# Later FFN input tiles turned by 32×32 vector transposes and SBUF-to-SBUF DMAs, with a new token-block layout for the turned tiles

A Trainium2 kernel in raw Bass for eight cores, reviewed for correctness before it was run.

## The reference

~~~python
import numpy as np
import jax
import jax.numpy as jnp
def _softmax(x, axis=-1):
    return jax.nn.softmax(x, axis=axis)
def _gelu(x):
    return jax.nn.gelu(x, approximate=True)
def _silu(x):
    return jax.nn.silu(x)
def _sigmoid(x):
    return jax.nn.sigmoid(x)
def _layernorm(x, axis=-1, eps=1e-5):
    m = jnp.mean(x, axis=axis, keepdims=True)
    v = jnp.var(x, axis=axis, keepdims=True)
    return (x - m) / jnp.sqrt(v + eps)
def _scatter_add(tgt, idx, src, axis=0):
    return tgt.at[idx].add(src)
def _segment_sum(src, seg, n):
    return jax.ops.segment_sum(src, seg, n)
kernel_name = 'mk_seq_preln_d1_jaxref_1024_c8040d'
def setup_inputs(seed: int = 0):
    np.random.seed(seed)
    _w = jnp.asarray
    def _L0_attn_setup():
        import jax, jax.numpy as jnp
        import numpy as np
        HEAD = 8
        BLOCK = 64
        D_MODEL = 1024
        key = jax.random.key(seed)
        ks = jax.random.split(key, 9)
        d = D_MODEL
        s = 0.02
        return {'src': jax.random.normal(ks[0], (4, 4096, d), dtype=jnp.float32), 'Wq': jax.random.normal(ks[1], (d, d), dtype=jnp.float32) * s, 'bq': jax.random.normal(ks[2], (d,), dtype=jnp.float32) * s, 'Wk': jax.random.normal(ks[3], (d, d), dtype=jnp.float32) * s, 'bk': jax.random.normal(ks[4], (d,), dtype=jnp.float32) * s, 'Wv': jax.random.normal(ks[5], (d, d), dtype=jnp.float32) * s, 'bv': jax.random.normal(ks[6], (d,), dtype=jnp.float32) * s, 'Wo': jax.random.normal(ks[7], (d, d), dtype=jnp.float32) * s, 'bo': jax.random.normal(ks[8], (d,), dtype=jnp.float32) * s}
    _L0_attn_in = _L0_attn_setup()
    def _L0_ffn_setup():
        import jax, jax.numpy as jnp
        import numpy as np
        import math
        BETA = 0.9
        THRESHOLD = 1.0
        NUM_STEPS = 5
        ALPHA = 2.0
        @jax.custom_vjp
        def spike_fn(u):
            return (u > 0).astype(u.dtype)
        def _spike_fwd(u):
            return (spike_fn(u), u)
        def _spike_bwd(u, g):
            s = jnp.pi / 2.0 * ALPHA * u
            return (g * (ALPHA / 2.0) / (1.0 + s * s),)
        spike_fn.defvjp(_spike_fwd, _spike_bwd)
        key = jax.random.key(seed)
        k1, k2, k3 = jax.random.split(key, 3)
        n_embd = 1024
        x = jax.random.normal(k1, (4, 2048, n_embd), dtype=jnp.float32)
        W_fc = jax.random.normal(k2, (4 * n_embd, n_embd), dtype=jnp.float32) / math.sqrt(n_embd)
        W_proj = jax.random.normal(k3, (n_embd, 4 * n_embd), dtype=jnp.float32) / math.sqrt(4 * n_embd)
        return {'x': x, 'W_fc': W_fc, 'W_proj': W_proj}
    _L0_ffn_in = _L0_ffn_setup()
    _d = {
        "L0_attn_src": _L0_attn_in["src"],
        "L0_attn_Wq": _L0_attn_in["Wq"],
        "L0_attn_bq": _L0_attn_in["bq"],
        "L0_attn_Wk": _L0_attn_in["Wk"],
        "L0_attn_bk": _L0_attn_in["bk"],
        "L0_attn_Wv": _L0_attn_in["Wv"],
        "L0_attn_bv": _L0_attn_in["bv"],
        "L0_attn_Wo": _L0_attn_in["Wo"],
        "L0_attn_bo": _L0_attn_in["bo"],
        "L0_ffn_W_fc": _L0_ffn_in["W_fc"],
        "L0_ffn_W_proj": _L0_ffn_in["W_proj"],
    }
    _x0 = _d["L0_attn_src"]
    _d["L0_attn_src"] = jax.random.normal(jax.random.fold_in(jax.random.key(seed), 1), (8, 2048, 1024), dtype=_x0.dtype)
    del _x0
    return _d
def reference(L0_attn_src, L0_attn_Wq, L0_attn_bq, L0_attn_Wk, L0_attn_bk, L0_attn_Wv, L0_attn_bv, L0_attn_Wo, L0_attn_bo, L0_ffn_W_fc, L0_ffn_W_proj):
    def _L0_attn_ref(src, Wq, bq, Wk, bk, Wv, bv, Wo, bo):
        import jax, jax.numpy as jnp
        import numpy as np
        HEAD = 8
        BLOCK = 64
        D_MODEL = 1024
        B, S, D = src.shape
        H, bs = (HEAD, BLOCK)
        dk = D // H
        nb = S // bs
        q = (src @ Wq + bq).reshape(B, nb, bs, H, dk)
        k = (src @ Wk + bk).reshape(B, nb, bs, H, dk)
        v = (src @ Wv + bv).reshape(B, nb, bs, H, dk)
        scores = jnp.einsum('bnqhd,bnkhd->bhnqk', q, k) * dk ** (-0.5)
        probs = jax.nn.softmax(scores, axis=-1)
        out = jnp.einsum('bhnqk,bnkhd->bnqhd', probs, v).reshape(B, S, D)
        return out @ Wo + bo
    def _L0_ffn_ref(x, W_fc, W_proj):
        import jax, jax.numpy as jnp
        import numpy as np
        import math
        BETA = 0.9
        THRESHOLD = 1.0
        NUM_STEPS = 5
        ALPHA = 2.0
        @jax.custom_vjp
        def spike_fn(u):
            return (u > 0).astype(u.dtype)
        def _spike_fwd(u):
            return (spike_fn(u), u)
        def _spike_bwd(u, g):
            s = jnp.pi / 2.0 * ALPHA * u
            return (g * (ALPHA / 2.0) / (1.0 + s * s),)
        spike_fn.defvjp(_spike_fwd, _spike_bwd)
        h = jnp.square(jax.nn.relu(jnp.einsum('bsd,fd->bsf', x, W_fc)))
        y = jnp.einsum('bsf,df->bsd', h, W_proj)
        def step(mem, _):
            reset = jax.lax.stop_gradient(spike_fn(mem - THRESHOLD))
            mem_new = BETA * mem + y - reset * THRESHOLD
            spk = spike_fn(mem_new - THRESHOLD)
            return (mem_new, spk)
        mem0 = jnp.zeros_like(y)
        _, spks = jax.lax.scan(step, mem0, None, length=NUM_STEPS)
        return jnp.sum(spks, axis=0) / NUM_STEPS
    x = L0_attn_src
    x = x + _L0_attn_ref(_layernorm(x, axis=-1), L0_attn_Wq, L0_attn_bq, L0_attn_Wk, L0_attn_bk, L0_attn_Wv, L0_attn_bv, L0_attn_Wo, L0_attn_bo)
    x = x + _L0_ffn_ref(_layernorm(x, axis=-1), L0_ffn_W_fc, L0_ffn_W_proj)
    return x
~~~

## The kernel before

This version passed the check below.

~~~python
from contextlib import ExitStack
import numpy as np
import concourse.bass as bass
import concourse.mybir as mybir
from concourse.bass_utils import run_bass_kernel_spmd
F32 = mybir.dt.float32
BF16 = mybir.dt.bfloat16
ALU = mybir.AluOpType
AX = mybir.AxisListType
ACT = mybir.ActivationFunctionType
T = 2048
D = 1024
F = 4096
DKS = float(128 ** (-0.5))
EPS = 1e-5
BETA = 0.9
THRESHOLD = 1.0
NUM_STEPS = 5
def spikes(y):
    f = np.float32
    mem, total = f(0.0), 0
    for _ in range(NUM_STEPS):
        reset = f(THRESHOLD) if mem - f(THRESHOLD) > 0 else f(0.0)
        mem = f(f(f(BETA) * mem) + y) - reset
        total += bool(mem - f(THRESHOLD) > 0)
    return total
def spike_levels():
    levels = []
    for k in range(1, NUM_STEPS + 1):
        lo, hi = np.float32(0.0), np.float32(4.0)
        while np.nextafter(lo, hi) < hi:
            mid = np.float32((np.float64(lo) + np.float64(hi)) / 2)
            if spikes(mid) >= k:
                hi = mid
            else:
                lo = mid
        levels.append(float(lo))
    return levels
def qk_keys(p, heads=range(8)):
    return [(kind, p, h) for h in heads for kind in "qk"]
def v_keys(p):
    return [("v", p, tt, half) for half in range(2) for tt in range(4)]
EARLY_UP = 21
def block_keys(b):
    if b == -1:
        return qk_keys(0)
    if b == 0:
        return qk_keys(1, range(4)) + v_keys(0) + qk_keys(1, range(4, 8)) + v_keys(1)
    if b < 3:
        return qk_keys(b + 1) + v_keys(b + 1)
    return [("up", 0, fc) for fc in range(EARLY_UP)]
def turn_p_head(b, s):
    h = (s - (11 if b == 0 else 3)) // 2
    return h if b >= 0 and s % 2 == 1 and 0 <= h < 8 else None
def values_head(b, s):
    return turn_p_head(b, s - 3)
HALVED = 3
WARM = 28
def main_order():
    keys = []
    for b in range(-1, 4):
        keys += block_keys(b)
        if b >= 0:
            keys += [("o", b, tt, half) for tt in range(4) for half in range(2)]
    keys += [("up", 0, fc) for fc in range(EARLY_UP, 32)]
    for t in range(1, 4):
        keys += [("up", t, fc) for fc in range(32)]
    return {k: n for n, k in enumerate(keys)}
LN_STATS, LN_RSTD, LN_SCALE = 0, 1, 2
def ln_unit(b, s, step):
    first, apart = {-1: (3, 3), 0: (14, 4)}.get(b, (2, 4))
    n, rest = divmod(s - first - step, apart)
    return 4 * (b + 2) + n if b <= 2 and rest == 0 and 0 <= n < 4 else None
def ln_turn(b, s):
    return ln_unit(b, s, 3 if b == -1 else 4)
LAST = [(2, 0, 512), (2, 512, 512), (3, 0, 512), (3, 512, 256), (3, 768, 256)]
def turn_order():
    keys = [("x", 0)]
    for b in range(-1, 4):
        for s in range(len(block_keys(b))):
            if (i := ln_turn(b, s)) is not None:
                keys.append(("x", i))
            if (h := turn_p_head(b, s)) is not None:
                keys.append(("pt", b, h))
    keys += [("x", i) for i in range(20, 32)]
    return {k: n for n, k in enumerate(keys)}
def build_nc():
    nc = bass.Bass("TRN2", target_bir_lowering=False)
    x_h = nc.dram_tensor("x", [T, D], F32, kind="ExternalInput").ap()
    wq_h = nc.dram_tensor("Wq", [8, 128, 1024], F32, kind="ExternalInput").ap()
    wk_h = nc.dram_tensor("Wk", [8, 128, 1024], F32, kind="ExternalInput").ap()
    wv_h = nc.dram_tensor("Wv", [2, 128, 4096], F32, kind="ExternalInput").ap()
    wo_h = nc.dram_tensor("Wo", [128, 8192], F32, kind="ExternalInput").ap()
    bias_h = nc.dram_tensor("bqkv", [128, 24], F32, kind="ExternalInput").ap()
    bo_h = nc.dram_tensor("bo", [D], F32, kind="ExternalInput").ap()
    w1_h = nc.dram_tensor("Wfc", [8, 128, 4096], F32, kind="ExternalInput").ap()
    w2_h = nc.dram_tensor("Wpr", [8, 128, 4096], F32, kind="ExternalInput").ap()
    out_h = nc.dram_tensor("out", [T, D], F32, kind="ExternalOutput").ap()
    x2_h = nc.dram_tensor("x2", [T, D], F32, kind="Internal").ap()
    ctx = ExitStack()
    e = ctx.enter_context
    base = (nc.sbuf_base + 63) // 64 * 64
    def at(name, offset, cols, dtype):
        return nc.alloc_sbuf_tensor_at(name, [128, cols], dtype, offset=base + offset)
    W1A, WQ, WK, WV, WO = 0, 49152, 65536, 81920, 98304
    WORK = 114688
    wq_sb = at("wq_sb", WQ, 8192, BF16)
    wk_sb = at("wk_sb", WK, 8192, BF16)
    wv_sb = at("wv_sb", WV, 8192, BF16)
    wo_sb = at("wo_sb", WO, 8192, BF16)
    xnt = [at(f"xnt_{i}", WORK + 8192 * i, 4096, BF16) for i in range(2)]
    q_sb = at("q_sb", WORK + 16384, 4096, BF16)
    k_sb = at("k_sb", WORK + 24576, 4096, BF16)
    V_AT, ATTN_AT = WORK + 32768, WORK + 40960
    v_sb = at("v_sb", V_AT, 4096, BF16)
    attn_sb = at("attn_sb", ATTN_AT, 4096, BF16)
    p_sb = [at(f"p_sb_{i}", WORK + 57344 + 512 * i, 256, BF16) for i in range(8)]
    bo_sb = at("bo_sb", WORK + 61440, 1024, F32)
    h_sb = [at(f"h_sb_{i}", WORK + 1024 * i, 512, BF16) for i in range(32)]
    xn2t = [at("xn2t_0", WORK + 49152, 4096, BF16), at("xn2t_1", WORK + 57344, 4096, BF16)]
    w1_at = [W1A + 8192 * i for i in range(6)] + [WQ, WQ + 8192]
    w2_at = [WK, WK + 8192, WV, WV + 8192, V_AT, ATTN_AT, WO, WO + 8192]
    w1_sb = [at(f"w1_sb_{i}", a, 4096, BF16) for i, a in enumerate(w1_at)]
    w2_sb = [at(f"w2_sb_{i}", a, 4096, BF16) for i, a in enumerate(w2_at)]
    xs = [at(f"xs_{i}", W1A + 32768 + 4096 * i, 1024, F32) for i in range(4)]
    xl = [at(f"xl_{i}", WORK + 65536 + 4096 * i, 1024, F32) for i in range(2)]
    xr = [at(f"xr_{i}", WORK + 73728 + 4096 * i, 1024, F32) for i in range(4)]
    xn = [at(f"xn_{i}", WORK + 90112 + 2048 * i, 1024, BF16) for i in range(2)]
    e_sb = [at(f"e_sb_{i}", WORK + 94208 + 1024 * i, 256, F32) for i in range(2)]
    pt_sb = [at(f"pt_sb_{i}", WORK + 96256 + 512 * i, 256, BF16) for i in range(2)]
    acc_sb = at("acc_sb", WORK + 94208, 1024, BF16)
    SMALL = WORK + 97280
    ident = at("ident", SMALL, 128, BF16)
    bias_sb = at("bias_sb", SMALL + 256, 24, F32)
    bqs_sb = at("bqs_sb", SMALL + 352, 8, F32)
    eps_sb = at("eps_sb", SMALL + 384, 1, F32)
    stat = [at(f"stat_{i}", SMALL + 416 + 64 * i, 12, F32) for i in range(2)]
    mv = [at(f"mv_{i}", SMALL + 544 + 32 * i, 2, F32) for i in range(2)]
    lnv = [at(f"lnv_{i}", SMALL + 608 + 32 * i, 1, F32) for i in range(2)]
    rstd = [at(f"rstd_{i}", SMALL + 672 + 32 * i, 1, F32) for i in range(2)]
    nmax = at("nmax", SMALL + 736, 4, F32)
    ssum = at("ssum", SMALL + 768, 4, F32)
    rsum = at("rsum", SMALL + 800, 4, F32)
    table_sb = at("table_sb", SMALL + 832, 1, F32)
    ps_m = [e(nc.psum_tensor(f"ps_m{i}", [128, 512], F32)) for i in range(3)]
    ps_t = e(nc.psum_tensor("ps_t", [128, 1024], BF16))
    ps_y = [e(nc.psum_tensor(f"ps_y{i}", [128, 1024], F32)) for i in range(2)]
    ps_s = [ps_y[0][:, 0:512], ps_y[0][:, 512:1024]]
    ps_v = ps_y[1]
    ps_x = [None] + [y.bitcast(BF16) for y in (ps_y[0][:, 512:1024], ps_v[:, 0:512], ps_v[:, 512:1024])]
    def sem(name):
        return e(nc.semaphore(name))
    ld_xr = [sem(f"ld_xr{i}") for i in range(4)]
    ld_xs = [sem(f"ld_xs{i}") for i in range(4)]
    ld_xl = [sem(f"ld_xl{i}") for i in range(2)]
    ld_bias, ld_bo, ld_wo = sem("ld_bias"), sem("ld_bo"), sem("ld_wo")
    ld_wq = [sem(f"ld_wq{i}") for i in range(8)]
    ld_wk = [sem(f"ld_wk{i}") for i in range(8)]
    ld_wv = [sem(f"ld_wv{i}") for i in range(2)]
    ld_w1 = [sem(f"ld_w1{i}") for i in range(8)]
    ld_w2 = [sem(f"ld_w2{i}") for i in range(8)]
    st_x2 = [sem(f"st_x2{i}") for i in range(4)]
    st_out = [sem(f"st_out{i}") for i in range(4)]
    st_last = sem("st_last")
    full_m = [sem(f"full_m{i}") for i in range(3)]
    free_m = [sem(f"free_m{i}") for i in range(3)]
    full_t, free_t = sem("full_t"), sem("free_t")
    full_x, free_x = sem("full_x"), sem("free_x")
    full_s, free_s = sem("full_s"), sem("free_s")
    full_v, free_v = sem("full_v"), sem("free_v")
    full_y, free_y = sem("full_y"), sem("free_y")
    ac_ln, ac_rstd, ac_exp = sem("ac_ln"), sem("ac_rstd"), sem("ac_exp")
    ve_var, ve_xn, ve_p, ve_sq = sem("ve_var"), sem("ve_xn"), sem("ve_p"), sem("ve_sq")
    ve_bqs, ve_eps, ve_out = sem("ve_bqs"), sem("ve_eps"), sem("ve_out")
    ve_c = sem("ve_c")
    gp_id, ve_zero = sem("gp_id"), sem("ve_zero")
    main_no = main_order()
    turn_no = turn_order()
    levels = spike_levels()
    def bank(key):
        return ps_m[main_no[key] % 3]
    def filled(key):
        return full_m[main_no[key] % 3], main_no[key] // 3 + 1
    def emptied(key):
        return free_m[main_no[key] % 3], main_no[key] // 3 + 1
    def last_bank(piece):
        tt, first, n = piece
        return ps_m[0][:, 0:n] if piece == LAST[-1] else ps_y[tt % 2][:, first:first + n]
    def ln_source(i):
        if i < 4:
            return xr[i], (ld_xr[i], 16)
        if i < 8:
            return xs[i - 4], (ld_xs[i - 4], 16)
        return xl[i % 2], (ld_xl[i % 2], 16 * ((i - 8) // 2 + 1))
    def turned(i):
        return (full_x, i) if 1 <= i <= 3 else (full_t, turn_no[("x", i)] + 1)
    def turned_copied(i):
        return (free_x, i) if 1 <= i <= 3 else (free_t, turn_no[("x", i)] + 1)
    def turn_bank(i):
        return ps_x[i] if 1 <= i <= 3 else ps_t[:]
    def ln_target(i):
        return xnt[i // 4 % 2] if i < 16 else xn2t[i // 4 % 2]
    def tensor_program(E):
        def turn_free(key):
            if turn_no[key] > 0:
                E.wait_ge(free_t, turn_no[key])
        def turn_x(i):
            E.wait_ge(ve_xn, i + 1)
            if i == 0:
                E.wait_ge(gp_id, 2)
            if i == 0 or i > 3:
                turn_free(("x", i))
            for c in range(8):
                m = E.transpose(turn_bank(i)[:, c * 128:(c + 1) * 128],
                                xn[i % 2][:, c * 128:(c + 1) * 128], ident[:])
            m.then_inc(turned(i)[0], 1)
        def main_free(key):
            if main_no[key] >= 3:
                E.wait_ge(free_m[main_no[key] % 3], main_no[key] // 3)
        def q_or_k(key):
            kind, p, h = key
            w_sb, loaded = (wq_sb, ld_wq) if kind == "q" else (wk_sb, ld_wk)
            if h == 0 and kind == "q":
                E.wait_ge(*turned_copied(4 * p + 3))
            if p == 0:
                E.wait_ge(loaded[h], 16)
            main_free(key)
            for c in range(8):
                k0 = h * 1024 + c * 128
                m = E.matmul(bank(key)[:], w_sb[:, k0:k0 + 128],
                             xnt[p % 2][:, c * 512:(c + 1) * 512],
                             start=(c == 0), stop=(c == 7))
            m.then_inc(filled(key)[0], 1)
        def q_or_k_half(key, half):
            kind, _, h = key
            w_sb, loaded = (wq_sb, ld_wq) if kind == "q" else (wk_sb, ld_wk)
            if half == 0:
                E.wait_ge(loaded[h], 16)
            if key == ("q", 0, 0):
                E.wait_ge(*turned_copied(2 * half))
                E.wait_ge(*turned_copied(2 * half + 1))
            for c in range(8):
                k0 = h * 1024 + c * 128
                t0 = c * 512 + half * 256
                m = E.matmul(bank(key)[:, half * 256:(half + 1) * 256], w_sb[:, k0:k0 + 128],
                             xnt[0][:, t0:t0 + 256], start=(c == 0), stop=(c == 7))
            return m
        def v_group(key):
            _, p, tt, half = key
            if p == 0:
                E.wait_ge(ld_wv[half], 16)
            main_free(key)
            for c in range(8):
                k0 = half * 4096 + c * 512
                m = E.matmul(bank(key)[:],
                             xnt[p % 2][:, c * 512 + tt * 128:c * 512 + (tt + 1) * 128],
                             wv_sb[:, k0:k0 + 512], start=(c == 0), stop=(c == 7))
            m.then_inc(filled(key)[0], 1)
        def o_group(key):
            _, p, tt, half = key
            if tt == 0 and half == 0:
                E.wait_ge(free_v, 8 * p + 8)
                if p == 0:
                    E.wait_ge(ld_wo, 16)
            main_free(key)
            for h in range(8):
                k0 = h * 1024 + half * 512
                m = E.matmul(bank(key)[:], attn_sb[:, h * 512 + tt * 128:h * 512 + (tt + 1) * 128],
                             wo_sb[:, k0:k0 + 512], start=(h == 0), stop=(h == 7))
            m.then_inc(filled(key)[0], 1)
        def up_group(key):
            _, t, fc = key
            if fc == 0:
                E.wait_ge(*turned_copied(16 + 4 * t + 3))
            if t == 0 and fc % 4 == 0:
                E.wait_ge(ld_w1[fc // 4], 16)
            main_free(key)
            for c in range(8):
                k0 = (fc % 4) * 1024 + c * 128
                m = E.matmul(bank(key)[:], w1_sb[fc // 4][:, k0:k0 + 128],
                             xn2t[t % 2][:, c * 512:(c + 1) * 512],
                             start=(c == 0), stop=(c == 7))
            m.then_inc(filled(key)[0], 1)
        def main(key):
            if key[0] in "qk":
                q_or_k(key)
            elif key[0] == "v":
                v_group(key)
            elif key[0] == "o":
                o_group(key)
            else:
                up_group(key)
        def scores(p, h):
            n = 8 * p + h
            E.wait_ge(*emptied(("q", p, h)))
            E.wait_ge(*emptied(("k", p, h)))
            if n >= 2:
                E.wait_ge(free_s, n - 1)
            for bl in range(8):
                m = E.matmul(
                    ps_s[n % 2][(bl // 4) * 64:(bl // 4) * 64 + 64,
                                (bl % 4) * 64:(bl % 4) * 64 + 64],
                    q_sb[:, h * 512 + bl * 64:h * 512 + (bl + 1) * 64],
                    k_sb[:, h * 512 + bl * 64:h * 512 + (bl + 1) * 64],
                    start=True, stop=True)
            m.then_inc(full_s, 1)
        def turn_p(p, h):
            E.wait_ge(ve_p, 8 * p + h + 1)
            turn_free(("pt", p, h))
            for i in range(2):
                m = E.transpose(ps_t[:, i * 128:(i + 1) * 128],
                                p_sb[h][:, i * 128:(i + 1) * 128], ident[:])
            m.then_inc(full_t, 1)
        def values(p, h):
            n = 8 * p + h
            E.wait_ge(free_t, turn_no[("pt", p, h)] + 1)
            if h % 4 == 0:
                E.wait_ge(*emptied(("v", p, 3, h // 4)))
            if n > 0:
                E.wait_ge(free_v, n)
            for bl in range(8):
                kb = (bl % 2) * 64
                p0 = (bl % 4) // 2 * 128 + (bl // 4) * 64
                o0 = (bl % 2) * 512 + (bl // 2) * 64
                v0 = (bl // 2) * 1024 + h * 128
                m = E.matmul(ps_v[:, o0:o0 + 64], v_sb[kb:kb + 64, v0:v0 + 128],
                             pt_sb[h % 2][kb:kb + 64, p0:p0 + 64], start=True, stop=True)
            m.then_inc(full_v, 1)
        def y_free(t, tt):
            n = 4 * t + tt
            if n == 0:
                E.wait_ge(free_s, 32)
            elif n == 1:
                E.wait_ge(free_v, 32)
            else:
                E.wait_ge(free_y, n - 1)
        def down_step(out, t, tt, fc, first, n):
            if tt == 0 and first == 0:
                E.wait_ge(ve_sq, 32 * t + fc + 1)
                if t == 0 and fc % 4 == 0:
                    E.wait_ge(ld_w2[fc // 4], 16)
            k0 = (fc % 4) * 1024 + first
            return E.matmul(out,
                            h_sb[fc][:, tt * 128:(tt + 1) * 128],
                            w2_sb[fc // 4][:, k0:k0 + n], start=(fc == 0), stop=(fc == 31))
        E.wait_ge(ve_zero, 1)
        for _ in range(WARM):
            E.matmul(ps_m[2][:], attn_sb[:, 0:128], attn_sb[:, 0:512], start=True, stop=True)
        turn_x(0)
        turn_x(1)
        for s, key in enumerate(block_keys(-1)[:HALVED]):
            q_or_k_half(key, 0)
            if s < 2:
                turn_x(2 + s)
        for b in range(-1, 4):
            for s, key in enumerate(block_keys(b)):
                if (i := ln_turn(b, s)) is not None:
                    turn_x(i)
                if b >= 0 and s % 2 == 0 and s < 16:
                    scores(b, s // 2)
                if (h := turn_p_head(b, s)) is not None:
                    turn_p(b, h)
                if (h := values_head(b, s)) is not None:
                    values(b, h)
                if b == -1 and s < HALVED:
                    q_or_k_half(key, 1).then_inc(filled(key)[0], 1)
                else:
                    main(key)
            if b >= 0:
                for tt in range(4):
                    for half in range(2):
                        main(("o", b, tt, half))
        for fc in range(EARLY_UP, 32):
            main(("up", 0, fc))
        for t in range(4):
            if t > 0:
                for fc in range(32):
                    main(("up", t, fc))
            for tt in range(4):
                y_free(t, tt)
                if t == 3 and tt >= 2:
                    for piece in (piece for piece in LAST if piece[0] == tt):
                        if piece == LAST[-1]:
                            E.wait_ge(free_m[0], sum(n % 3 == 0 for n in main_no.values()))
                        for fc in range(32):
                            m = down_step(last_bank(piece), t, tt, fc, *piece[1:])
                        m.then_inc(full_y, 1)
                    continue
                for fc in range(32):
                    if t < 3 and tt in (1, 2) and fc % 16 == 0:
                        turn_x(16 + 4 * (t + 1) + 2 * (tt - 1) + fc // 16)
                    for half in range(2):
                        m = down_step(ps_y[tt % 2][:, half * 512:(half + 1) * 512],
                                      t, tt, fc, half * 512, 512)
                m.then_inc(full_y, 1)
    def scalar_program(E):
        def ln_rstd(i):
            E.wait_ge(ve_var, i + 1)
            E.activation(lnv[i % 2][:], mv[i % 2][:, 1:2], ACT.Ln,
                         bias=eps_sb[:, 0:1]).then_inc(ac_ln, 1)
            E.wait_ge(ac_ln, i + 1)
            E.activation(rstd[i % 2][:], lnv[i % 2][:], ACT.Exp, scale=-0.5).then_inc(ac_rstd, 1)
        def turn_copy(i):
            E.wait_ge(*turned(i))
            dst = ln_target(i)[:].rearrange("p (c t) -> p c t", c=8)
            E.copy(dst[:, :, (i % 4) * 128:(i % 4 + 1) * 128],
                   turn_bank(i).rearrange("p (c t) -> p c t", c=8)).then_inc(turned_copied(i)[0], 1)
        def main(key):
            E.wait_ge(*filled(key))
            if key[0] == "q":
                h = key[2]
                if key == ("q", 0, 0):
                    E.wait_ge(ve_bqs, 1)
                    E.wait_ge(ld_bias, 16)
                m = E.activation(q_sb[:, h * 512:(h + 1) * 512], bank(key)[:], ACT.Identity,
                                 bias=bqs_sb[:, h:h + 1], scale=DKS)
            elif key[0] == "k":
                h = key[2]
                m = E.activation(k_sb[:, h * 512:(h + 1) * 512], bank(key)[:], ACT.Identity,
                                 bias=bias_sb[:, 8 + h:9 + h])
            else:
                m = E.activation(h_sb[key[2]][:], bank(key)[:], ACT.Relu)
            m.then_inc(emptied(key)[0], 1)
        def exps(p, h):
            n = 8 * p + h
            E.wait_ge(free_s, n + 1)
            E.activation(e_sb[n % 2][:], e_sb[n % 2][:], ACT.Exp).then_inc(ac_exp, 1)
        def store_x2(p, tt):
            for half in range(2):
                E.wait_ge(*emptied(("o", p, tt, half)))
            j = 4 * p + tt
            E.dma_start(out=x2_h[j * 128:(j + 1) * 128, :], in_=xr[tt][:]).then_inc(st_x2[tt], 16)
        def value_copy(p, h):
            E.wait_ge(full_v, 8 * p + h + 1)
            src = bass.AP(ps_v[:].tensor, 0, [[1024, 128], [512, 2], [64, 4], [1, 64]])
            dst = bass.AP(attn_sb[:].tensor, h * 512, [[4096, 128], [64, 2], [128, 4], [1, 64]])
            E.activation(dst, src, ACT.Identity,
                         bias=bias_sb[:, 16 + h:17 + h]).then_inc(free_v, 1)
        E.dma_start(out=bias_sb[:], in_=bias_h).then_inc(ld_bias, 16)
        E.wait_ge(ve_eps, 1)
        E.activation(table_sb[:], eps_sb[:], ACT.Ln)
        ln_rstd(0)
        ln_rstd(1)
        turn_copy(0)
        turn_copy(1)
        ln_rstd(2)
        ln_rstd(3)
        turn_copy(2)
        turn_copy(3)
        for b in range(-1, 4):
            for s, key in enumerate(block_keys(b)):
                if (i := ln_turn(b, s)) is not None:
                    turn_copy(i)
                if (h := values_head(b, s)) is not None:
                    value_copy(b, h)
                if b == -1 and (i := ln_unit(b, s, LN_RSTD)) is not None:
                    ln_rstd(i)
                if key[0] != "v":
                    main(key)
                if b >= 0 and s % 2 == 0 and s < 16:
                    exps(b, s // 2)
                if b >= 0 and (i := ln_unit(b, s, LN_RSTD)) is not None:
                    ln_rstd(i)
            if b >= 0:
                for tt in range(4):
                    store_x2(b, tt)
        for fc in range(EARLY_UP, 32):
            main(("up", 0, fc))
        for t in range(4):
            if t > 0:
                for fc in range(32):
                    main(("up", t, fc))
            if t < 3:
                i = 20 + 4 * t
                ln_rstd(i)
                ln_rstd(i + 1)
                turn_copy(i)
                ln_rstd(i + 2)
                turn_copy(i + 1)
                ln_rstd(i + 3)
                turn_copy(i + 2)
                turn_copy(i + 3)
    def vector_program(E):
        steps = 0
        def chained(instruction):
            nonlocal steps
            steps += 1
            instruction.then_inc(ve_c, 1)
            return steps
        def ln_stats(i):
            src, loaded = ln_source(i)
            E.wait_ge(*loaded)
            chained(E.bn_stats(stat[i % 2][:, 0:6], src[:, 0:512]))
            n = chained(E.bn_stats(stat[i % 2][:, 6:12], src[:, 512:1024]))
            E.wait_ge(ve_c, n)
            E.bn_aggr(mv[i % 2][:], stat[i % 2][:]).then_inc(ve_var, 1)
        def ln_scale(i):
            src, _ = ln_source(i)
            E.wait_ge(ac_rstd, i + 1)
            if i >= 2:
                E.wait_ge(*turned(i - 2))
            E.tensor_scalar(xn[i % 2][:], src[:], mv[i % 2][:, 0:1], rstd[i % 2][:, 0:1],
                            ALU.subtract, ALU.mult).then_inc(ve_xn, 1)
        def softmax_shift(p, h):
            n = 8 * p + h
            s4 = ps_s[n % 2][:, 0:256].rearrange("p (g k) -> p g k", g=4)
            E.wait_ge(full_s, n + 1)
            c = chained(E.tensor_reduce(nmax[:], s4, AX.X, ALU.max, negate=True))
            E.wait_ge(ve_c, c)
            E.tensor_tensor(e_sb[n % 2][:].rearrange("p (g k) -> p g k", g=4), s4,
                            nmax[:].unsqueeze(2).broadcast_to([128, 4, 64]),
                            ALU.add).then_inc(free_s, 1)
        def softmax_scale(p, h):
            n = 8 * p + h
            e4 = e_sb[n % 2][:].rearrange("p (g k) -> p g k", g=4)
            E.wait_ge(ac_exp, n + 1)
            c = chained(E.tensor_reduce(ssum[:], e4, AX.X, ALU.add))
            E.wait_ge(ve_c, c)
            c = chained(E.reciprocal(rsum[:], ssum[:]))
            E.wait_ge(ve_c, c)
            E.tensor_tensor(p_sb[h][:].rearrange("p (g k) -> p g k", g=4), e4,
                            rsum[:].unsqueeze(2).broadcast_to([128, 4, 64]),
                            ALU.mult).then_inc(ve_p, 1)
        def p_copy(p, h):
            E.wait_ge(full_t, turn_no[("pt", p, h)] + 1)
            E.tensor_copy(pt_sb[h % 2][:], ps_t[:, 0:256]).then_inc(free_t, 1)
        def v_copy(key):
            _, p, tt, half = key
            E.wait_ge(*filled(key))
            v0 = tt * 1024 + half * 512
            E.tensor_copy(v_sb[:, v0:v0 + 512], bank(key)[:]).then_inc(emptied(key)[0], 1)
        def add_bo(p, tt):
            E.wait_ge(ld_xr[tt], 16 * (p + 1))
            if p == 0 and tt == 0:
                E.wait_ge(ld_bo, 16)
            return chained(E.tensor_tensor(xr[tt][:], xr[tt][:], bo_sb[:], ALU.add))
        def o_add(p, tt, added):
            E.wait_ge(ve_c, added)
            for half in range(2):
                key = ("o", p, tt, half)
                hs = slice(half * 512, (half + 1) * 512)
                E.wait_ge(*filled(key))
                E.tensor_tensor(xr[tt][:, hs], bank(key)[:], xr[tt][:, hs],
                                ALU.add).then_inc(emptied(key)[0], 1)
        def square(t, fc):
            E.wait_ge(*emptied(("up", t, fc)))
            E.tensor_tensor(h_sb[fc][:], h_sb[fc][:], h_sb[fc][:], ALU.mult).then_inc(ve_sq, 1)
        def spike_count(y, acc, x, before, last):
            if before > 0:
                E.wait_ge(ve_out, before)
            c = chained(E.tensor_single_scalar(acc, y, levels[0], ALU.is_gt))
            for level in levels[1:]:
                E.wait_ge(ve_c, c)
                m = E.scalar_tensor_tensor(acc, y, level, acc, ALU.is_gt, ALU.add)
                if level != levels[-1]:
                    c = chained(m)
            m.then_inc(free_y, 1)
            E.wait_ge(free_y, last)
            E.scalar_tensor_tensor(x, acc, 1.0 / NUM_STEPS, x, ALU.mult,
                                   ALU.add).then_inc(ve_out, 1)
        def outputs(t, tt):
            n = 4 * t + tt
            E.wait_ge(full_y, n + 1)
            E.wait_ge(ld_xr[tt], 16 * (5 + t))
            spike_count(ps_y[tt % 2][:], acc_sb[:], xr[tt][:], n, n + 1)
        E.memset(eps_sb[:], EPS).then_inc(ve_eps, 1)
        E.memset(attn_sb[:, 0:512], 0.0).then_inc(ve_zero, 1)
        ln_stats(0)
        ln_stats(1)
        ln_scale(0)
        ln_scale(1)
        ln_stats(2)
        ln_stats(3)
        ln_scale(2)
        ln_scale(3)
        E.wait_ge(ld_bias, 16)
        E.tensor_single_scalar(bqs_sb[:], bias_sb[:, 0:8], DKS, ALU.mult).then_inc(ve_bqs, 1)
        for b in range(-1, 4):
            keys = block_keys(b)
            added = {}
            for s, key in enumerate(keys):
                if b >= 0 and s % 2 == 0 and s < 16:
                    softmax_shift(b, s // 2)
                if (h := turn_p_head(b, s)) is not None:
                    p_copy(b, h)
                if b >= 0 and s % 2 == 1 and s < 16:
                    softmax_scale(b, s // 2)
                if (i := ln_unit(b, s, LN_SCALE)) is not None:
                    ln_scale(i)
                if (i := ln_unit(b, s, LN_STATS)) is not None:
                    ln_stats(i)
                if key[0] == "v":
                    v_copy(key)
                if b == 3 and s > 0:
                    square(0, s - 1)
                if b >= 0 and s >= len(keys) - 4:
                    tt = s - (len(keys) - 4)
                    added[tt] = add_bo(b, tt)
            if b == 3:
                square(0, EARLY_UP - 1)
            if b >= 0:
                for tt in range(4):
                    o_add(b, tt, added[tt])
        for fc in range(EARLY_UP, 32):
            square(0, fc)
        for t in range(4):
            if t > 0:
                outputs(t - 1, 3)
                for fc in range(32):
                    square(t, fc)
            if t < 3:
                i = 20 + 4 * t
                ln_stats(i)
                ln_stats(i + 1)
                ln_scale(i)
                ln_scale(i + 1)
                ln_stats(i + 2)
                outputs(t, 0)
                ln_scale(i + 2)
                ln_stats(i + 3)
                ln_scale(i + 3)
            else:
                outputs(t, 0)
            outputs(t, 1)
            if t < 3:
                outputs(t, 2)
        for n, (tt, first, cols) in enumerate(LAST):
            cs = slice(first, first + cols)
            E.wait_ge(full_y, 15 + n)
            E.wait_ge(ld_xr[tt], 16 * 8)
            spike_count(last_bank((tt, first, cols)), acc_sb[:, cs], xr[tt][:, cs],
                        max(14, 13 + n if n < 4 else 16), 15 + n)
    def gpsimd_program(E):
        def w_load(dst, src, done):
            E.dma_start(out=dst, in_=src).then_inc(done, 16)
        def store_out(t, tt):
            j = 4 * t + tt
            E.wait_ge(ve_out, j + 1)
            E.dma_start(out=out_h[j * 128:(j + 1) * 128, :], in_=xr[tt][:]).then_inc(st_out[tt], 16)
        def w1_load(i):
            w_load(w1_sb[i][:], w1_h[i], ld_w1[i])
        def w2_load(i):
            w_load(w2_sb[i][:], w2_h[i], ld_w2[i])
        E.iota(ident[:], [[1, 128]], base=0, channel_multiplier=-1,
               allow_small_or_imprecise_dtypes=True).then_inc(gp_id, 1)
        E.wait_ge(gp_id, 1)
        E.tensor_single_scalar(ident[:], ident[:], 0.0, ALU.is_equal).then_inc(gp_id, 1)
        E.wait_ge(ld_xr[0], 16)
        for h in range(8):
            hs = slice(h * 1024, (h + 1) * 1024)
            if h >= 2:
                E.wait_ge(ld_wq[h - 2], 16)
            w_load(wq_sb[:, hs], wq_h[h], ld_wq[h])
            if h >= 2:
                E.wait_ge(ld_wk[h - 2], 16)
            w_load(wk_sb[:, hs], wk_h[h], ld_wk[h])
        for half in range(2):
            E.wait_ge(ld_wk[6 + half], 16)
            w_load(wv_sb[:, half * 4096:(half + 1) * 4096], wv_h[half], ld_wv[half])
        E.wait_ge(*filled(("v", 0, 0, 0)))
        w_load(wo_sb[:], wo_h, ld_wo)
        for i in range(6):
            E.wait_ge(*filled(("v", i // 2 + 1, 0, 0) if i % 2 else ("q", i // 2 + 1, 4)))
            w1_load(i)
        E.wait_ge(*filled(("q", 3, 7)))
        w1_load(6)
        w1_load(7)
        E.wait_ge(*filled(("k", 3, 7)))
        w2_load(0)
        w2_load(1)
        E.wait_ge(*filled(("v", 3, 3, 1)))
        w2_load(2)
        w2_load(3)
        E.wait_ge(full_v, 32)
        w2_load(4)
        E.wait_ge(*filled(("o", 3, 3, 1)))
        w2_load(5)
        w2_load(6)
        w2_load(7)
        for t in range(3):
            for tt in range(4):
                store_out(t, tt)
    def sync_program(E):
        def rows(src, j):
            return src[j * 128:(j + 1) * 128, :]
        def xl_load(i):
            src = rows(x_h, i) if i < 16 else rows(x2_h, i - 16)
            if i >= 10:
                E.wait_ge(ve_xn, i - 1)
            if i >= 16:
                E.wait_ge(st_x2[i % 4], 16 * ((i - 16) // 4 + 1))
            E.dma_start(out=xl[i % 2][:], in_=src).then_inc(ld_xl[i % 2], 16)
        def xr_load(k, tt):
            src = rows(x_h, 4 * k + tt) if k < 4 else rows(x2_h, 4 * (k - 4) + tt)
            if 0 < k < 5:
                E.wait_ge(st_x2[tt], 16 * k)
            elif k > 4:
                E.wait_ge(st_out[tt], 16 * (k - 4))
            E.dma_start(out=xr[tt][:], in_=src).then_inc(ld_xr[tt], 16)
        for tt in range(4):
            xr_load(0, tt)
        for i in range(4):
            E.wait_ge(ld_wk[i], 16)
            E.dma_start(out=xs[i][:], in_=rows(x_h, 4 + i)).then_inc(ld_xs[i], 16)
        E.wait_ge(ld_wv[1], 16)
        E.dma_start(out=bo_sb[:], in_=bass.AP(bo_h.tensor, 0, [[0, 128], [1, 1024]])).then_inc(ld_bo, 16)
        xl_load(8)
        xl_load(9)
        for b in range(3):
            for i in (4 * b + 10, 4 * b + 11):
                xl_load(i)
            if b > 0:
                for tt in range(4):
                    xr_load(b, tt)
            for i in (4 * b + 12, 4 * b + 13):
                xl_load(i)
        for tt in range(4):
            xr_load(3, tt)
        for t in range(4):
            if 0 < t < 3:
                for i in (4 * t + 20, 4 * t + 21):
                    xl_load(i)
            for tt in range(4):
                xr_load(4 + t, tt)
            if t < 3:
                for i in (4 * t + 22, 4 * t + 23):
                    xl_load(i)
        for tt in range(2):
            E.wait_ge(ve_out, 13 + tt)
            E.dma_start(out=rows(out_h, 12 + tt), in_=xr[tt][:]).then_inc(st_last, 16)
        for n, (tt, first, cols) in enumerate(LAST):
            cs = slice(first, first + cols)
            E.wait_ge(ve_out, 15 + n)
            E.dma_start(out=rows(out_h, 12 + tt)[:, cs], in_=xr[tt][:, cs]).then_inc(st_last, 16)
        for tt in range(4):
            E.wait_ge(st_out[tt], 16 * 3)
        E.wait_ge(st_last, 16 * 7)
    with nc.Block() as block:
        @block.tensor
        def _(E):
            tensor_program(E)
        @block.vector
        def _(E):
            vector_program(E)
        @block.scalar
        def _(E):
            scalar_program(E)
        @block.gpsimd
        def _(E):
            gpsimd_program(E)
        @block.sync
        def _(E):
            sync_program(E)
    ctx.close()
    return nc
_NC_CACHE = None
def get_nc():
    global _NC_CACHE
    if _NC_CACHE is None:
        _NC_CACHE = build_nc()
    return _NC_CACHE
def kernel(L0_attn_src, L0_attn_Wq, L0_attn_bq, L0_attn_Wk, L0_attn_bk,
           L0_attn_Wv, L0_attn_bv, L0_attn_Wo, L0_attn_bo,
           L0_ffn_W_fc, L0_ffn_W_proj):
    nc = get_nc()
    def f32(a):
        return np.asarray(a, dtype=np.float32)
    def whole(a):
        return np.ascontiguousarray(a)
    x = f32(L0_attn_src)
    def by_head(w):
        return whole(f32(w).reshape(8, 128, 8, 128).transpose(2, 1, 0, 3).reshape(8, 128, 1024))
    wv = f32(L0_attn_Wv).reshape(8, 128, 2, 512).transpose(2, 1, 0, 3).reshape(2, 128, 4096)
    wo = f32(L0_attn_Wo).reshape(8, 128, 1024).transpose(1, 0, 2).reshape(128, 8192)
    bias = np.stack([f32(b).reshape(8, 128) for b in (L0_attn_bq, L0_attn_bk, L0_attn_bv)])
    w1 = f32(L0_ffn_W_fc).reshape(8, 4, 128, 8, 128).transpose(0, 4, 1, 3, 2).reshape(8, 128, 4096)
    w2 = f32(L0_ffn_W_proj).reshape(1024, 8, 4, 128).transpose(1, 3, 2, 0).reshape(8, 128, 4096)
    common = {
        "Wq": by_head(L0_attn_Wq),
        "Wk": by_head(L0_attn_Wk),
        "Wv": whole(wv),
        "Wo": whole(wo),
        "bqkv": whole(bias.transpose(2, 0, 1).reshape(128, 24)),
        "bo": whole(f32(L0_attn_bo)),
        "Wfc": whole(w1),
        "Wpr": whole(w2),
    }
    in_maps = [dict(common, x=whole(x[c])) for c in range(8)]
    res = run_bass_kernel_spmd(nc, in_maps, core_ids=list(range(8)))
    return np.stack([res.results[c]["out"] for c in range(8)], axis=0)
~~~

## The change

The normalised activations of FFN token tiles 1 to 3 (`i` from 20 to 31) are no longer transposed on TensorE between the down-projection matmuls. VectorE transposes 32×32 blocks into `blk`. Sixteen DMAs per tile then move the blocks to their partitions in `xn2t`, and a permuted row load makes the pieces contiguous. Turned tiles change to the layout (token block, channel chunk, token), so ScalarE's copies out of PSUM become contiguous and matmuls read tokens through a strided view. `xn2t` becomes a single buffer, and the freed space holds `blk`.

~~~diff
--- before.py
+++ after.py
@@ -72,8 +72,9 @@
     n, rest = divmod(s - first - step, apart)
     return 4 * (b + 2) + n if b <= 2 and rest == 0 and 0 <= n < 4 else None
 def ln_turn(b, s):
     return ln_unit(b, s, 3 if b == -1 else 4)
+BY_DMA = 20
 LAST = [(2, 0, 512), (2, 512, 512), (3, 0, 512), (3, 512, 256), (3, 768, 256)]
 def turn_order():
     keys = [("x", 0)]
     for b in range(-1, 4):
@@ -81,9 +82,8 @@
             if (i := ln_turn(b, s)) is not None:
                 keys.append(("x", i))
             if (h := turn_p_head(b, s)) is not None:
                 keys.append(("pt", b, h))
-    keys += [("x", i) for i in range(20, 32)]
     return {k: n for n, k in enumerate(keys)}
 def build_nc():
     nc = bass.Bass("TRN2", target_bir_lowering=False)
     x_h = nc.dram_tensor("x", [T, D], F32, kind="ExternalInput").ap()
@@ -116,9 +116,10 @@
     attn_sb = at("attn_sb", ATTN_AT, 4096, BF16)
     p_sb = [at(f"p_sb_{i}", WORK + 57344 + 512 * i, 256, BF16) for i in range(8)]
     bo_sb = at("bo_sb", WORK + 61440, 1024, F32)
     h_sb = [at(f"h_sb_{i}", WORK + 1024 * i, 512, BF16) for i in range(32)]
-    xn2t = [at("xn2t_0", WORK + 49152, 4096, BF16), at("xn2t_1", WORK + 57344, 4096, BF16)]
+    xn2t = at("xn2t", WORK + 49152, 4096, BF16)
+    blk = at("blk", WORK + 57344, 4096, BF16)
     w1_at = [W1A + 8192 * i for i in range(6)] + [WQ, WQ + 8192]
     w2_at = [WK, WK + 8192, WV, WV + 8192, V_AT, ATTN_AT, WO, WO + 8192]
     w1_sb = [at(f"w1_sb_{i}", a, 4096, BF16) for i, a in enumerate(w1_at)]
     w2_sb = [at(f"w2_sb_{i}", a, 4096, BF16) for i, a in enumerate(w2_at)]
@@ -165,8 +166,10 @@
     full_m = [sem(f"full_m{i}") for i in range(3)]
     free_m = [sem(f"free_m{i}") for i in range(3)]
     full_t, free_t = sem("full_t"), sem("free_t")
     full_x, free_x = sem("full_x"), sem("free_x")
+    ve_blk = sem("ve_blk")
+    ld_turn = sem("ld_turn")
     full_s, free_s = sem("full_s"), sem("free_s")
     full_v, free_v = sem("full_v"), sem("free_v")
     full_y, free_y = sem("full_y"), sem("free_y")
     ac_ln, ac_rstd, ac_exp = sem("ac_ln"), sem("ac_rstd"), sem("ac_exp")
@@ -197,10 +200,16 @@
     def turned_copied(i):
         return (free_x, i) if 1 <= i <= 3 else (free_t, turn_no[("x", i)] + 1)
     def turn_bank(i):
         return ps_x[i] if 1 <= i <= 3 else ps_t[:]
-    def ln_target(i):
-        return xnt[i // 4 % 2] if i < 16 else xn2t[i // 4 % 2]
+    def ln_tile(n):
+        return xnt[n % 2] if n < 4 else xn2t
+    def tokens(turned_tile, c, first, n):
+        return turned_tile[:].rearrange("p (i c t) -> p i c t", i=4, c=8)[:, first:first + n, c, :]
+    def tile_turned(n):
+        if 4 * n < BY_DMA:
+            return turned_copied(4 * n + 3)
+        return ld_turn, 256 * (n + 1 - BY_DMA // 4)
     def tensor_program(E):
         def turn_free(key):
             if turn_no[key] > 0:
                 E.wait_ge(free_t, turn_no[key])
@@ -220,16 +229,15 @@
         def q_or_k(key):
             kind, p, h = key
             w_sb, loaded = (wq_sb, ld_wq) if kind == "q" else (wk_sb, ld_wk)
             if h == 0 and kind == "q":
-                E.wait_ge(*turned_copied(4 * p + 3))
+                E.wait_ge(*tile_turned(p))
             if p == 0:
                 E.wait_ge(loaded[h], 16)
             main_free(key)
             for c in range(8):
                 k0 = h * 1024 + c * 128
-                m = E.matmul(bank(key)[:], w_sb[:, k0:k0 + 128],
-                             xnt[p % 2][:, c * 512:(c + 1) * 512],
+                m = E.matmul(bank(key)[:], w_sb[:, k0:k0 + 128], tokens(xnt[p % 2], c, 0, 4),
                              start=(c == 0), stop=(c == 7))
             m.then_inc(filled(key)[0], 1)
         def q_or_k_half(key, half):
             kind, _, h = key
@@ -240,11 +248,10 @@
                 E.wait_ge(*turned_copied(2 * half))
                 E.wait_ge(*turned_copied(2 * half + 1))
             for c in range(8):
                 k0 = h * 1024 + c * 128
-                t0 = c * 512 + half * 256
                 m = E.matmul(bank(key)[:, half * 256:(half + 1) * 256], w_sb[:, k0:k0 + 128],
-                             xnt[0][:, t0:t0 + 256], start=(c == 0), stop=(c == 7))
+                             tokens(xnt[0], c, 2 * half, 2), start=(c == 0), stop=(c == 7))
             return m
         def v_group(key):
             _, p, tt, half = key
             if p == 0:
@@ -252,9 +259,9 @@
             main_free(key)
             for c in range(8):
                 k0 = half * 4096 + c * 512
                 m = E.matmul(bank(key)[:],
-                             xnt[p % 2][:, c * 512 + tt * 128:c * 512 + (tt + 1) * 128],
+                             xnt[p % 2][:, tt * 1024 + c * 128:tt * 1024 + (c + 1) * 128],
                              wv_sb[:, k0:k0 + 512], start=(c == 0), stop=(c == 7))
             m.then_inc(filled(key)[0], 1)
         def o_group(key):
             _, p, tt, half = key
@@ -270,16 +277,16 @@
             m.then_inc(filled(key)[0], 1)
         def up_group(key):
             _, t, fc = key
             if fc == 0:
-                E.wait_ge(*turned_copied(16 + 4 * t + 3))
+                E.wait_ge(*tile_turned(4 + t))
             if t == 0 and fc % 4 == 0:
                 E.wait_ge(ld_w1[fc // 4], 16)
             main_free(key)
             for c in range(8):
                 k0 = (fc % 4) * 1024 + c * 128
                 m = E.matmul(bank(key)[:], w1_sb[fc // 4][:, k0:k0 + 128],
-                             xn2t[t % 2][:, c * 512:(c + 1) * 512],
+                             tokens(xn2t, c, 0, 4),
                              start=(c == 0), stop=(c == 7))
             m.then_inc(filled(key)[0], 1)
         def main(key):
             if key[0] in "qk":
@@ -386,10 +393,8 @@
                             m = down_step(last_bank(piece), t, tt, fc, *piece[1:])
                         m.then_inc(full_y, 1)
                     continue
                 for fc in range(32):
-                    if t < 3 and tt in (1, 2) and fc % 16 == 0:
-                        turn_x(16 + 4 * (t + 1) + 2 * (tt - 1) + fc // 16)
                     for half in range(2):
                         m = down_step(ps_y[tt % 2][:, half * 512:(half + 1) * 512],
                                       t, tt, fc, half * 512, 512)
                 m.then_inc(full_y, 1)
@@ -401,11 +406,10 @@
             E.wait_ge(ac_ln, i + 1)
             E.activation(rstd[i % 2][:], lnv[i % 2][:], ACT.Exp, scale=-0.5).then_inc(ac_rstd, 1)
         def turn_copy(i):
             E.wait_ge(*turned(i))
-            dst = ln_target(i)[:].rearrange("p (c t) -> p c t", c=8)
-            E.copy(dst[:, :, (i % 4) * 128:(i % 4 + 1) * 128],
-                   turn_bank(i).rearrange("p (c t) -> p c t", c=8)).then_inc(turned_copied(i)[0], 1)
+            E.copy(ln_tile(i // 4)[:, i % 4 * 1024:(i % 4 + 1) * 1024],
+                   turn_bank(i)).then_inc(turned_copied(i)[0], 1)
         def main(key):
             E.wait_ge(*filled(key))
             if key[0] == "q":
                 h = key[2]
@@ -471,16 +475,10 @@
                 for fc in range(32):
                     main(("up", t, fc))
             if t < 3:
                 i = 20 + 4 * t
-                ln_rstd(i)
-                ln_rstd(i + 1)
-                turn_copy(i)
-                ln_rstd(i + 2)
-                turn_copy(i + 1)
-                ln_rstd(i + 3)
-                turn_copy(i + 2)
-                turn_copy(i + 3)
+                for j in range(4):
+                    ln_rstd(i + j)
     def vector_program(E):
         steps = 0
         def chained(instruction):
             nonlocal steps
@@ -496,12 +494,24 @@
             E.bn_aggr(mv[i % 2][:], stat[i % 2][:]).then_inc(ve_var, 1)
         def ln_scale(i):
             src, _ = ln_source(i)
             E.wait_ge(ac_rstd, i + 1)
-            if i >= 2:
+            if 2 <= i < BY_DMA + 2:
                 E.wait_ge(*turned(i - 2))
+            elif i >= BY_DMA + 2:
+                E.wait_ge(ve_blk, i - 2 - BY_DMA + 1)
             E.tensor_scalar(xn[i % 2][:], src[:], mv[i % 2][:, 0:1], rstd[i % 2][:, 0:1],
                             ALU.subtract, ALU.mult).then_inc(ve_xn, 1)
+            if i >= BY_DMA:
+                ln_blocks(i)
+        def ln_blocks(i):
+            n, u = divmod(i, 4)
+            if u == 0 and i > BY_DMA:
+                E.wait_ge(*tile_turned(n - 1))
+            E.wait_ge(ve_xn, i + 1)
+            dst = blk[:].rearrange("p (a c u t) -> p c a u t", a=4, c=8, u=4)
+            E.transpose(dst[:, :, :, u, :],
+                        xn[i % 2][:].rearrange("p (c a t) -> p c a t", c=8, a=4)).then_inc(ve_blk, 1)
         def softmax_shift(p, h):
             n = 8 * p + h
             s4 = ps_s[n % 2][:, 0:256].rearrange("p (g k) -> p g k", g=4)
             E.wait_ge(full_s, n + 1)
@@ -683,21 +693,36 @@
     def sync_program(E):
         def rows(src, j):
             return src[j * 128:(j + 1) * 128, :]
         def xl_load(i):
-            src = rows(x_h, i) if i < 16 else rows(x2_h, i - 16)
+            n, u = divmod(i, 4)
             if i >= 10:
                 E.wait_ge(ve_xn, i - 1)
-            if i >= 16:
-                E.wait_ge(st_x2[i % 4], 16 * ((i - 16) // 4 + 1))
+            src = (x_h if n < 4 else x2_h)[n % 4 * 512:(n % 4 + 1) * 512, :]
+            if i < BY_DMA:
+                if n >= 4:
+                    E.wait_ge(st_x2[u], 16 * (n - 3))
+                src = rows(src, u)
+            else:
+                for tt in range(4):
+                    E.wait_ge(st_x2[tt], 16 * (n - 3))
+                src = src.rearrange("(i u t) d -> u i t d", i=4, u=4)[u]
             E.dma_start(out=xl[i % 2][:], in_=src).then_inc(ld_xl[i % 2], 16)
         def xr_load(k, tt):
             src = rows(x_h, 4 * k + tt) if k < 4 else rows(x2_h, 4 * (k - 4) + tt)
             if 0 < k < 5:
                 E.wait_ge(st_x2[tt], 16 * k)
             elif k > 4:
                 E.wait_ge(st_out[tt], 16 * (k - 4))
             E.dma_start(out=xr[tt][:], in_=src).then_inc(ld_xr[tt], 16)
+        def turn_tile(n):
+            E.wait_ge(ve_blk, 4 * n + 4 - BY_DMA)
+            E.wait_ge(*filled(("up", n - 5, 31)))
+            dst = ln_tile(n)
+            for i in range(4):
+                for a in range(4):
+                    E.dma_start(out=dst[32 * a:32 * a + 32, i * 1024:(i + 1) * 1024],
+                                in_=blk[32 * i:32 * i + 32, a * 1024:(a + 1) * 1024]).then_inc(ld_turn, 16)
         for tt in range(4):
             xr_load(0, tt)
         for i in range(4):
             E.wait_ge(ld_wk[i], 16)
@@ -724,8 +749,9 @@
                 xr_load(4 + t, tt)
             if t < 3:
                 for i in (4 * t + 22, 4 * t + 23):
                     xl_load(i)
+                turn_tile(5 + t)
         for tt in range(2):
             E.wait_ge(ve_out, 13 + tt)
             E.dma_start(out=rows(out_h, 12 + tt), in_=xr[tt][:]).then_inc(st_last, 16)
         for n, (tt, first, cols) in enumerate(LAST):
~~~

## The check

The check is the build for the chip, then a run in the instruction-level simulator with its race detector on. The run must end, and the outputs must be finite and agree with the reference within bounds. The ways it can end:

A. it passes
B. a data race: two accesses to the same memory (SBUF, PSUM or DRAM) that nothing orders, a PSUM bank conflict among them
C. a semaphore race: a wait that different increments can meet, or an increment or clear that is not ordered with a wait and can change what the wait sees
D. deadlock or hang: instructions wait on each other for ever, whether the build finds the cycle, the simulator stops, or the run times out
E. NaN or inf turns up in an output or on the way
F. wrong values: finite, but they differ from the reference by more than the check allows
G. a read of memory that was never written or still holds another tile's data, or an access out of bounds
H. the build refuses the kernel: no space, an operand or instruction that the hardware rules do not allow, or a check of the builder such as low-precision accumulation
I. the chip stops the program with an error

## The review, before the run

**Index algebra of the new path.** The load `"(i u t) d -> u i t d"` puts token q·128+u·32+τ on partition 32q+τ.
- The vector transpose swaps τ with the low channel bits r. So `blk[32q+r, a, c, u, τ]` holds channel c·128+32a+r.
- `turn_tile` copies `blk[32*i:32*i+32, a*1024:...]` to `dst[32*a:32*a+32, i*1024:...]`. This gives `xn2t[32a+r, i, c, u·32+τ]`, which is token i·128+t and channel c·128+p.
- That is what `tokens(xn2t, c, 0, 4)` reads. The four `u` passes fill all 4096 columns of `blk`, so nothing unwritten is read.

**Layout for tiles 0 to 4.** `turn_copy` writes block `i % 4` at 1024 columns each. `v_group` reads `tt * 1024 + c * 128`, and the half groups read blocks 2·half and 2·half+1. All three agree. The half-0 reads end at column 2048, where `turn_copy(2)` begins.

**`xn2t`, now single.** `turn_tile` waits for `filled(("up", n - 5, 31))`, so all reads of the old tile on in-order TensorE are over. TensorE had already waited for `turn_copy(19)`, which covers the write-after-write. The next reads wait for `tile_turned(4 + t)`.

**`blk` over `p_sb` and `bo_sb`.** The first write is `ln_blocks(20)`, after block 3.
- The last `p_sb` read, by `turn_p(3, 7)`, is covered by the `full_t` wait in `p_copy`.
- The `bo_sb` reads belong to VectorE itself and are waited through `ve_c` in `o_add`.
- Reuse at `i` = 24 and 28 waits for `tile_turned(n - 1)`, so the DMAs have finished reading.

**`xn`.** `ln_scale(20)` and `ln_scale(21)` wait for `turned(18)` and `turned(19)`. From 22 on, the wait `ve_blk >= i - 21` is exactly `ln_blocks(i - 2)`. The same-engine read after write is covered by `ve_xn >= i + 1`.

**Semaphores.**
- `ld_turn` gets 16 DMAs × 16 = 256 per tile, and waits are 256, 512 and 768. Each wait needs every outstanding increment. The next batch waits for up-group 31, which follows TensorE's wait, and for the next `ve_blk` values, which follow VectorE's wait.
- `ve_blk` is waited at 4, 8 and 12.
- The removed `turn_order` keys were the last ones, so no `free_t` value shifts.

**DRAM.** Each permuted load touches all four row blocks of its tile. It waits for every `st_x2[tt]` at 16·(n−3), so the stores are complete.

**Deadlock.** `xl_load(20)` now needs all four `st_x2 >= 32`, which `xr_load(2, tt)` just before it already required.
- `turn_tile(5)` needs `ln_scale(23)`, behind `outputs(0, 0)`. That needs down-projection 0 and `xr_load(4, 0)`, both issued earlier.
- TensorE finishes the whole down-projection of t = 0 without `ld_turn`.
- At t = 1, `xr_load(5, 3)` needs `outputs(0, 3)`, which precedes the squares on VectorE.
- ScalarE's `ln_rstd(i + j)` waits only on `ve_var` and on its own `ac_ln`. The same pattern repeats for t = 2.

**Numerics.** The block transposes and DMAs only move bf16 values, so `xn2t` holds what TensorE's transposes gave. Spike thresholds are unchanged.

**Least trust: operand forms at the build.**
- The permuted load pairs `[128, 1024]` in SBUF with `[4, 32, 1024]` in DRAM. Element counts match. The Trainium skill's DMA page ("DMA: Bandwidth & Descriptors") takes the engine count from a divisor of both outer dims, 4 here, so unequal outer dims are not foreign to the DGE.
- The matmul's moving operand is `[128, 4, 128]` against a `[128, 512]` output. That is 512 columns in one bank with unit inner step.
- The vector transpose has three free dims with an inner run of 32, equal shapes and dtype on both sides, and both operands in SBUF. The skill's VectorE page gives independently transposed 32×32 blocks on this path, as the mapping needs.

A strict equal-shape check in the builder would be the way to fail. Nothing shown states one.

Chances: A 76%, B 3%, C 2%, D 2%, E 0.5%, F 4%, G 1%, H 11%, I 0.5%.

Forecast: A

## The result

The version passed the check. It also gave the right result on a Trainium2 chip.

## Which parts matter

Each of these was run through the same check:

- the change without its part at lines 687 to 728 (from `src = rows(x_h, i) if i < 16 else rows(x2_h, i - 16)`) of the kernel before: deadlocked ("DeadlockException: Deadlock detected! / simulate(): machine quiescent with 5 timeline(s) still parked — deadlock: /   core 0 I-2985: parked on SemWait { wait: SyncWait { sync_type: semaphore, id: 167, ant_name: Some("ld_turn"), wait_mode: sem_ge_imm, wait_value: Some(256), wait_reg: None }, receive_overhead_ns: 12 }")

## Why

The run shows that the version passes. Apart from one run with a part left out, the account below comes from reading the code.

**The new producer of `ld_turn`.** With the lines in `sync_program` left out, nothing issues `turn_tile`, so nothing increments `ld_turn`. That run deadlocked on `ld_turn` at 256, which is `tile_turned(5)`.

Two places wait for 256: TensorE's `up_group` at `("up", 1, 0)`, and VectorE's `ln_blocks(24)`. On VectorE, `square(1, 0)` stands before `ln_blocks(24)`. It waits for `emptied(("up", 1, 0))`, which ScalarE gives only after TensorE fills that bank. TensorE is therefore the engine that reaches 256 first, and the engines behind it stop in turn.

With the part in place, SyncE issues `turn_tile(5)` during its t = 0 trip. It needs `ve_blk` at 4, which is `ln_blocks(23)`, and `filled(("up", 0, 31))`. On TensorE that fill stands before the wait for tile 5, so the wait for it closes no cycle. Had the call stood before `xl_load(22)`, it would have waited for a tile not yet loaded (not run).

**One `xn2t` in place of two.** `E.wait_ge(*filled(("up", n - 5, 31)))` holds the DMAs until the last matmul of the old tile has read it. The `ve_blk` wait in `turn_tile` implies the same order: on VectorE `square(0, 31)` waits for `emptied(("up", 0, 31))` before `ln_blocks(20)`, and the later tiles follow the same pattern. By reading, the line states the order directly but is not the sole thing that gives it (not run). The next tile's reads wait through `tile_turned(4 + t)`.

**`blk`.** Sixteen DMAs read it. VectorE's next write waits at `E.wait_ge(*tile_turned(n - 1))` for all of them. Each batch adds 16 × 16 = 256, and the waits are 256, 512 and 768. A batch cannot start before the previous one has been waited for on both engines. TensorE's wait precedes up-group 31, and VectorE's wait precedes the next four `ve_blk` increments. Waiting for a partial count could leave some of the sixteen copies in flight (not run).

**`xn`.** For `i` from 22 on, `ve_blk` is waited at `i - 2 - BY_DMA + 1`, which is exactly the count after `ln_blocks(i - 2)`. `E.wait_ge(ve_xn, i + 1)` orders the scale before the transpose that reads its output on the same engine. The Trainium skill's VectorE page reports stale data for such a read without a semaphore.

**Index chain.** Partition 32q+τ holds token q·128+u·32+τ after the permuted load. The block transpose swaps τ with the low channel bits, and the DMA moves block row i, chunk a to partition group a, token block i. The result is channel c·128+p and token i·128+t, which is what `tokens(xn2t, c, 0, 4)` reads. A swap of `i` and `a` on one side of the DMA would permute channels and tokens and give finite wrong values (not run).

**Permuted rows in DRAM.** Each `xl` load from `i` = 20 on now touches all four row blocks of its tile, and it waits for all four `st_x2`. For the first load of each tile, the old single wait, on `st_x2[0]`, would not by itself cover the other three stores. Here the earlier `xr_load` calls on SyncE already wait for the same counts (`xr_load(2, tt)` for tile 5, `xr_load(3, tt)` for tile 6, `xr_load(4, tt)` for tile 7), so the order holds through them as well (not run).

**Not settled.** The deadlock stopped the run with the part left out, so it says nothing about the permuted load on its own or about the individual waits. None of the waits was removed singly.

## On a chip

The result states that this version gave the right values on a Trainium2 chip, so the block transpose, the strided matmul operand and the permuted load hold there for that run. That statement does not show how much slack the orderings have; nothing shown repeats the run or times it.

## The review in hindsight

The review forecast A and was right. What decided it was the work on `ld_turn` and `blk`: it counted 16 DMAs × 16 = 256 per tile, set that against 256, 512 and 768, and found that each batch starts only after both waiting engines have passed the earlier value.

The deadlock part also placed `turn_tile(5)` against the down-projection and `outputs(0, 0)` in code order. The run with the SyncE part left out stops at that same semaphore and value.

The index algebra from the DRAM view to `tokens` closed the wrong-values case.

The largest doubt, 11% for H, was on operand forms: the four-block load, the `[128, 4, 128]` moving operand and the three-dimensional vector transpose. The build accepted all three. The code shown could not settle these beforehand, so keeping a reserve there was reasonable.

## What to carry to other kernels

When a path moves from one engine to another, check that the new producer of its semaphore exists and that every wait value equals the full sum of the increments of the work it waits for; here, leaving out the issuing part stopped the kernel at the first `ld_turn` wait. When many DMAs share one semaphore, wait only for the whole batch, and make sure the next batch cannot start before this one has landed, for instance by starting it behind an engine's wait for the whole batch, since the skill's DMA page says an intermediate value does not tell which bytes have landed.
